# A change to a kernel

A Trainium2 kernel in Tile. Each change is traced through the code before it is run; then its result is given, and at the end why.

## The inputs

From the reference program:

~~~python
kernel_name = 'mk_flamingo_gated_d4_seqx_r4_de1ee5'
~~~

The reference program's inputs, by name, type and shape:

~~~text
x: float32 [8, 256, 256]
ctx_1024: float32 [8, 256, 256]
mask_Bx1xSxS2_ik1: int32 [8, 1, 256, 256]
g_xattn: float32 [4]
g_ffn: float32 [4]
L0_ffn_routing_token: float32 [256]
L0_ffn_light_gamma: float32 [256]
L0_ffn_light_w1: float32 [256, 128]
L0_ffn_light_b1: float32 [128]
L0_ffn_light_w2: float32 [128, 256]
L0_ffn_light_b2: float32 [256]
L0_ffn_heavy_gamma: float32 [256]
L0_ffn_heavy_w1: float32 [256, 1024]
L0_ffn_heavy_b1: float32 [1024]
L0_ffn_heavy_w2: float32 [1024, 256]
L0_ffn_heavy_b2: float32 [256]
L1_xattn_Wq: float32 [256, 256]
L1_xattn_bq: float32 [256]
L1_xattn_Wk: float32 [256, 256]
L1_xattn_bk: float32 [256]
L1_xattn_Wv: float32 [256, 256]
L1_xattn_bv: float32 [256]
L1_xattn_Wo: float32 [256, 256]
L1_xattn_bo: float32 [256]
L1_ffn_Wr: float32 [256, 8]
L1_ffn_W1: float32 [8, 256, 1024]
L1_ffn_b1: float32 [8, 1024]
L1_ffn_W2: float32 [8, 1024, 256]
L1_ffn_b2: float32 [8, 256]
L2_xattn_W_q: float32 [256, 256]
L2_xattn_W_k: float32 [256, 256]
L2_xattn_W_v: float32 [256, 256]
L2_xattn_W_o: float32 [256, 256]
L2_xattn_b_o: float32 [256]
L2_ffn_norm_weight: float32 [256]
L2_ffn_gate_w: float32 [8, 256]
L2_ffn_w1: float32 [8, 512, 256]
L2_ffn_b1: float32 [8, 512]
L2_ffn_w2: float32 [8, 256, 512]
L2_ffn_b2: float32 [8, 256]
L3_xattn_Wq: float32 [256, 256]
L3_xattn_bq: float32 [256]
L3_xattn_Wkv: float32 [256, 512]
L3_xattn_bkv: float32 [512]
L3_xattn_Wo: float32 [256, 256]
L3_xattn_bo: float32 [256]
L3_ffn_w1: float32 [1024, 256]
L3_ffn_conv_w: float32 [1024, 1, 3]
L3_ffn_conv_b: float32 [1024]
L3_ffn_w2: float32 [256, 1024]
~~~

## The kernel

This version passes the check below. Parts that the changes do not touch are left out, as marked.

~~~python
from contextlib import ExitStack
import concourse.bass as bass
import concourse.tile as tile
from concourse import mybir
from concourse.masks import make_identity
from concourse._compat import with_exitstack
F32 = mybir.dt.float32
BF16 = mybir.dt.bfloat16
I32 = mybir.dt.int32
AF = mybir.ActivationFunctionType
ALU = mybir.AluOpType
AX = mybir.AxisListType
P = 128
B, S, D = 8, 256, 256
NH, DK = 16, 16
T = B * S
NT = T // P
DC = D // P
BLK = 512
NB = T // BLK
TPB = BLK // P
NE = 8
NTL = 2 * T // P + NE - 1
NEG = -(2.0**100)
WSETS = 3
PER = -(-NTL // WSETS)
EARLY = 2
LAG, AHEAD, VLAG = 15, 3, 1
QP = (0, 1, 0, 1, 2, 0, 1)
KP = (0, 1, 1, 0, 0, 2, 2)
RND = 12582912.0
@with_exitstack
def kernel_body(ctx: ExitStack, tc: tile.TileContext, a: dict, out: bass.AP):
    nc = tc.nc
    const = ctx.enter_context(tc.tile_pool(name="const", bufs=1))
    xpool = ctx.enter_context(tc.tile_pool(name="xpool", bufs=1))
    awpool = ctx.enter_context(tc.tile_pool(name="awpool", bufs=1))
    keep = ctx.enter_context(tc.tile_pool(name="keep", bufs=1))
    work = ctx.enter_context(tc.tile_pool(name="work", bufs=2))
    small = ctx.enter_context(tc.tile_pool(name="small", bufs=4))
    ps_s = ctx.enter_context(tc.tile_pool(name="ps_s", bufs=3, space=bass.MemoryType.PSUM))
    ps_t = ctx.enter_context(tc.tile_pool(name="ps_t", bufs=2, space=bass.MemoryType.PSUM))
    ps_o = ctx.enter_context(tc.tile_pool(name="ps_o", bufs=1, space=bass.MemoryType.PSUM))
    ps_m = ctx.enter_context(tc.tile_pool(name="ps_m", bufs=2, space=bass.MemoryType.PSUM))
    dram = ctx.enter_context(tc.tile_pool(name="dram", bufs=1, space=bass.MemoryType.DRAM))
# ... lines 46 to 48 left out
    for b in range(B):
        for i in range(2):
            t = 2 * b + i
            xt = xpool.tile([P, D], F32, tag=f"x{t}", name=f"x{t}")
            x.append(xt)
# ... lines 54 to 61 left out
    HC = P // DK
# ... lines 63 to 74 left out
    before = const.tile([P, P], F32, tag="before", name="before")
# ... lines 76 to 79 left out
    tg = const.tile([P, 8], F32, tag="tg", name="tg")
    nc.scalar.activation(tg, graw, AF.Tanh)
    def load(name, shape, src):
        t = const.tile(shape, F32, tag=name, name=name)
        nc.scalar.dma_start(t, src)
        return t
    def row(name):
        t = small.tile([1, D], F32, tag="row", name=f"row_{name}", bufs=1)
# ... lines 88 to 91 left out
    def stats(tiles, name):
        n = len(tiles)
        st = small.tile([P, TPB, 6], F32, tag="lnst", name=f"lnst_{name}")
        mv = small.tile([P, TPB, 2], F32, tag="lnmv", name=f"lnmv_{name}")
        for i, t in enumerate(tiles):
# ... lines 97 to 100 left out
    def rsqrt(v, c, op, n, name):
        ve = small.tile([P, TPB], F32, tag="rsv", name=f"rsv_{name}")
        nc.vector.tensor_scalar(ve[:, :n], v, c, None, op)
        rs = small.tile([P, TPB], F32, tag="rsr", name=f"rsr_{name}")
        nc.gpsimd.tensor_tensor(rs[:, :n], ve[:, :n], nhalf[:, :n], ALU.pow)
        return rs
    def layernorm(tiles, dst, name):
        mv, rs = stats(tiles, name)
        for i, t in enumerate(tiles):
            nc.vector.tensor_scalar(
                dst[:, i, :], x[t], mv[:, i, 0:1], rs[:, i : i + 1], ALU.subtract, ALU.mult
# ... lines 112 to 115 left out
    def mm(out, lhsT, rhs, start, stop):
        pin(nc.tensor.matmul(
            out, lhsT=lhsT, rhs=rhs, start=start, stop=stop, skip_group_check=True
        ))
    def turn(out, in_, idn):
        pin(nc.tensor.transpose(out, in_, idn))
    def split(dst, src, tmp, engine):
        engine.tensor_copy(dst[0], src)
        engine.tensor_tensor(tmp, src, dst[0], ALU.subtract)
        engine.tensor_copy(dst[1], tmp)
        engine.tensor_tensor(dst[2], tmp, dst[1], ALU.subtract)
    kkeep = [
        keep.tile([P, HC, DC, S], BF16, tag=f"ks{k}", name=f"kstack_{k}") for k in range(EARLY)
    ]
    vkeep = [
        keep.tile([P, 2, NH, 2 * DK], F32, tag=f"va{k}", name=f"va_{k}") for k in range(EARLY)
    ]
    def ones_of(engine, ks, va):
        engine.memset(ks[96:P], 1.0)
        engine.memset(va[:, :, :, DK : DK + 1], 1.0)
        engine.memset(va[:, :, :, DK + 1 :], 0.0)
    def attention(layers):
        stacks, vas = {}, []
        pool = None
        lay = {}
        def setup(l):
            y = lay[l] = {"bq": None, "bk": None}
            for n in "qkvo":
                w = awpool.tile([P, DC, D], F32, tag=f"w{n}", name=f"w{n}{l}")
                nc.sync.dma_start(w, a[f"L{l}_w{n}"].rearrange("(c p) o -> p c o", p=P))
                y[n] = w
            bv = None
            if l in (1, 3):
                y["bq"] = load(f"bq{l}", [P, DC], a[f"L{l}_bq"])
                nc.vector.tensor_scalar(y["bq"], y["bq"], 1.0 / DK**0.5, None, ALU.mult)
                y["bk"] = load(f"bk{l}", [P, DC], a[f"L{l}_bk"])
                bv = load(f"bv{l}", [P, DC], a[f"L{l}_bv"])
            bo = row(f"L{l}_bo")
# ... lines 154 to 160 stand in the diff
            y["gb"] = keep.tile([P, D], F32, tag="gb", name=f"gb{l}")
            nc.vector.tensor_scalar(y["gb"], pb, tg[:, l : l + 1], None, ALU.mult)
        def stack(src, s, j):
            n = f"{s}{layers[0]}_{j}"
            pc = keep.tile([P, 3, DC * S], BF16, tag="pc", name=f"pc_{n}", bufs=2)
            r = keep.tile([P, DC * S], F32, tag="res", name=f"res_{n}")
            split(
                [pc[:, k] for k in range(3)], src.rearrange("p c s -> p (c s)"), r,
                nc.gpsimd if j and pool is not None else nc.vector,
            )
            dr = dram.tile([3, P, DC * S], BF16, tag=f"{s}dr", name=f"dr_{n}", bufs=2)
            nc.sync.dma_start(dr.rearrange("i p n -> p i n"), pc)
            st = stacks[s][j % 3].rearrange("r h c s -> r (h c s)")
            rows = dr.rearrange("i (d h) n -> (i d) (h n)", h=HC)
            part, k = QP if s == "q" else KP, 0
            while k < NS:
                e = k + 1
                while e < NS and part[e] == part[e - 1] + 1:
                    e += 1
                nc.sync.dma_start(
                    st[k * DK : e * DK], rows[part[k] * DK : (part[e - 1] + 1) * DK]
                )
                k = e
            return stacks[s][j % 3]
        ops = {}
        def prep(j, l, b):
            n = f"{l}_{b}"
            o = ops[j] = {"l": l, "b": b}
            def begin():
                if j < 3 and (j >= EARLY or l == 0):
                    ones_of(nc.vector if j < EARLY else nc.gpsimd, stacks["k"][j], vas[j])
                o["nm"] = pool.tile([P, 2, NH], F32, tag="nm", name=f"nm_{n}", bufs=3)
            def context():
                for i in range(2):
                    nc.sync.dma_start(x[2 * b + i], a["x"][b, i * P : (i + 1) * P, :])
                cx = pool.tile([P, 2, D], F32, tag="cx", name=f"cx_{n}", bufs=1)
                nc.sync.dma_start(cx, a["ctx_1024"][b].rearrange("(i p) d -> p i d", p=P))
                mk = pool.tile([P, 2, S], I32, tag="mk", name=f"mk_{n}", bufs=1)
# ... lines 199 to 204 left out
            def contextT():
# ... lines 206 to 214 left out
                ctxT.append(cT)
# ... lines 216 to 234 left out
            def norm():
                xn = work.tile([P, 2, D], F32, tag="xn2", name=f"xn_{n}")
                mv, rs = stats([2 * b, 2 * b + 1], f"a{n}")
                for i in range(2):
# ... lines 239 to 242 left out
                    nc.vector.tensor_scalar(
                        d_, x_, mv[:, i, 0:1], rs[:, i : i + 1], ALU.subtract, ALU.mult
# ... lines 245 to 266 left out
            def proj(s, oc):
                if oc == 0:
                    o["p"] = bank(ps_m, "m", f"p{s}_{n}").rearrange("p (c s) -> p c s", c=DC)
                    o["t"] = keep.tile([P, DC, S], F32, tag=f"{s}T", name=f"{s}T_{n}")
                src = o["xs"] if s == "q" else ctxT[b]
                for c in range(DC):
                    mm(
                        o["p"][:, oc, :], lay[l][s][:, c, oc * P : (oc + 1) * P], src[:, c, :],
                        c == 0, c == DC - 1,
                    )
                bias = lay[l][f"b{s}"]
                scale = 1.0 / DK**0.5 if s == "q" else 1.0
                dst = o["t"][:, oc, :]
                if bias is not None:
                    nc.scalar.activation(
                        dst, o["p"][:, oc, :], AF.Identity, bias=bias[:, oc : oc + 1], scale=scale
                    )
                elif s == "q":
                    nc.scalar.mul(dst, o["p"][:, oc, :], scale)
                else:
                    nc.scalar.copy(dst, o["p"][:, oc, :])
                if oc:
                    o[f"{s}s"] = stack(o["t"], s, j)
            def vals(i):
                if i == 0:
                    o["p"] = bank(ps_m, "m", f"pv_{n}").rearrange("p (i d) -> p i d", i=2)
                for c in range(DC):
                    mm(
                        o["p"][:, i, :], ctxT[b][:, c, i * P : (i + 1) * P], lay[l]["v"][:, c, :],
                        c == 0, c == DC - 1,
                    )
                nc.scalar.copy(
                    vas[j % 3][:, i, :, 0:DK], o["p"][:, i, :].rearrange("p (h d) -> p h d", d=DK)
                )
            if l == 0:
                return [
                    (-3, begin), (-3, context), (-2, norm), (3, normT), (4, contextT), (5, biasT),
                    (6, contextV),
                ]
            kv = [
                (4, lambda: proj("k", 0)), (5, lambda: proj("k", 1)),
# ... lines 308 to 314 stand in the diff
                (2, lambda: proj("q", 0)), (3, lambda: proj("q", 1)),
            ] + kv
        pT, po, oS = {}, {}, {}
        def scores(u):
            j, h = divmod(u, NH)
            c, hh = divmod(h, HC)
            o = ops[j]
            l = o["l"]
            sc = bank(ps_s, "s", f"sc_{layers[0]}_{u}").rearrange("p (i k) -> p i k", i=2)
            for i in range(2):
                mm(
                    sc[:, i, :], o["qs"][:NR, hh, c, i * P : (i + 1) * P], o["ks"][:NR, hh, c, :],
                    i == 0, l > 0 and i == 1,
                )
            if l == 0:
                mm(sc, identb, o["bias"], False, True)
            nm = nc.vector.tensor_reduce(o["nm"][:, :, h], sc, AX.X, ALU.max, negate=True)
            if u - LAG in hold:
                pin(nm)
        def parts(j, c):
            n = f"{layers[0]}_{j}_{c}"
            o = ops[j]
            o["mp", c] = pool.tile([P, 2, 3, HC], BF16, tag="mp", name=f"mp_{n}", bufs=3)
            r = pool.tile([P, 2, HC], F32, tag="mr", name=f"mr_{n}")
            split(
                [o["mp", c][:, :, k] for k in range(3)], o["nm"][:, :, c * HC : (c + 1) * HC], r,
                nc.vector,
            )
        def rows(j, c):
            n = f"{layers[0]}_{j}_{c}"
            o = ops[j]
            pn = bank(ps_m, "m", f"pn_{n}").bitcast(BF16)[: 3 * HC, :S]
            for i in range(2):
                turn(
                    pn[:, i * P : (i + 1) * P],
                    o["mp", c][:, i].rearrange("p k h -> p (k h)"), identb,
                )
            mt = pool.tile([3 * HC, S], BF16, tag="mt", name=f"mt_{n}", bufs=3)
# ... lines 353 to 369 left out
        def values(j, g):
# ... lines 371 to 373 left out
            ps = [pT.pop(j * NH + 4 * g + i) for i in range(4)]
# ... lines 375 to 382 left out
            if g % 2:
                nc.scalar.copy(oS[j][:, g - 1 : g + 1, :], po.pop(j))
        def finish(j, l, b):
            gate = tg[:, l : l + 1]
            def sums(i):
# ... lines 388 to 392 left out
                rd = small.tile([P, NH, 1], F32, tag="rd", name=f"rd_{n}")
                nc.vector.reciprocal(rd, acc[:, :, DK : DK + 1])
                o = pool.tile([P, D], F32, tag="o", name=f"o_{n}")
                nc.vector.tensor_tensor(
                    o.rearrange("p (h d) -> p h d", d=DK), acc[:, :, 0:DK],
                    rd.to_broadcast([P, NH, DK]), ALU.mult,
                )
                if l == 0:
                    xt = x[2 * b + i]
                    nc.vector.scalar_tensor_tensor(xt, o, gate, xt, ALU.mult, ALU.add)
                ops[j]["o", i] = o
            def back(i):
                n = f"{l}_{b}_{i}"
                o = ops[j]["o", i]
                pm = bank(ps_m, "m", f"pm_{n}")
                for c in range(DC):
                    turn(pm[:, c * P : (c + 1) * P], o[:, c * P : (c + 1) * P], ident)
                oT = pool.tile([P, D], F32, tag="oT", name=f"oT_{n}")
                nc.scalar.copy(oT, pm[:, :D])
                ops[j]["oT", i] = oT
            def out(i):
                xt, oT = x[2 * b + i], ops[j]["oT", i]
                py = bank(ps_m, "m", f"py_{l}_{b}_{i}")[:, :D]
                for c in range(DC):
                    mm(py, oT[:, c * P : (c + 1) * P], lay[l]["o"][:, c, :], c == 0, c == DC - 1)
                nc.vector.scalar_tensor_tensor(xt, py, gate, xt, ALU.mult, ALU.add)
            steps = (sums, back, out) if l else (sums,)
            return [
                (5 + 2 * k + i, lambda f=f, i=i: f(i))
                for k, f in enumerate(steps) for i in range(2)
            ]
        jobs = [(l, b) for l in layers for b in range(B)]
        NU = len(jobs) * NH
        todo, early = {}, []
        def plan(at, f, *args):
            todo.setdefault(at, []).append(lambda: f(*args))
        for j, (l, b) in enumerate(jobs):
            if l and b == 0:
# ... lines 431 to 437 stand in the diff
                at = NH * j + HC * c + HC - LAG
                plan(at, parts, j, c)
                plan(at + 2, rows, j, c)
            for at, f in finish(j, l, b):
                plan(NH * (j + 1) + at, f)
        def own(s, k):
            return pool.tile([P, HC, DC, S], BF16, tag=f"{s}s{k}", name=f"{s}stack{layers[0]}_{k}", bufs=1)
        stacks["k"] = list(kkeep)
        vas += vkeep
        hold = set()
        def run(pool_, extra=(), ahead=()):
            nonlocal pool
            pool = pool_
            for at, f in ahead:
                plan(at, f)
                hold.add(at)
            stacks["k"] += [own("k", k) for k in range(EARLY, 3)]
            stacks["q"] = [own("q", k) for k in range(3)]
            vas.extend(
                pool.tile(
                    [P, 2, NH, 2 * DK], F32, tag=f"va{k}", name=f"va{layers[0]}_{k}", bufs=1
                )
                for k in range(EARLY, 3)
            )
            for at, f in extra:
                plan(at, f)
            for u in range(min(todo), max(max(todo), NU + VLAG + 4) + 1):
                if 0 <= u + LAG < NU:
                    scores(u + LAG)
                if 0 <= u < NU:
                    probs(u)
                v = u - VLAG - 4
                if 0 <= v < NU and v % 4 == 0:
                    values(v // NH, v % NH // 4)
                for f in todo.pop(u, ()):
                    f()
        return early, run
# ... lines 475 to 478 left out
    def sumsq(xn, name):
        n = xn.shape[1]
        ss = small.tile([P, TPB], F32, tag="ss", name=f"ss_{name}")
# ... lines 482 to 485 left out
    def turn_pair(src, name):
        pv = bank(ps_m, "m", f"pt_{name}").rearrange("p (c s) -> p c s", c=DC)
        for i in range(2):
            for c in range(DC):
                turn(pv[:, c, i * P : (i + 1) * P], src[:, i, c * P : (c + 1) * P], ident)
        return pv
    def ffn0(pool):
        NL, NHV = 128, 1024
        nh = (NL + NHV) // P
        w = {}
        def load_weights():
            w1 = pool.tile([P, DC, NL + NHV], F32, tag="f0w1", name="f0w1", bufs=1)
            w2 = pool.tile([P, nh, D], F32, tag="f0w2", name="f0w2", bufs=1)
# ... lines 499 to 512 left out
            b1 = const.tile([P, nh], F32, tag="f0b1", name="f0b1")
# ... lines 514 to 516 left out
            for k, n in enumerate(("light", "heavy")):
                nc.scalar.dma_start(b2[:, k, :], a[f"L0_ffn_{n}_b2"].partition_broadcast(P))
            nc.vector.tensor_tensor(b2[:, 0, :], b2[:, 0, :], b2[:, 1, :], ALU.add)
            nc.vector.tensor_scalar(b2[:, 0, :], b2[:, 0, :], tg[:, 4:5], None, ALU.mult)
# ... lines 521 to 526 left out
        def element(b):
            n, o = f"f0_{b}", {}
            tiles = [2 * b, 2 * b + 1]
            def norm():
                xn = o["xn"] = normed(tiles, n)
                rn = rsqrt(sumsq(xn, n), 1e-24, ALU.max, 2, f"rn{n}")
                for i, t in enumerate(tiles):
# ... lines 534 to 540 left out
            def hidden():
                o["h"] = []
                for hc in range(nh):
# ... lines 544 to 549 left out
                    h = pool.tile([P, S], F32, tag="f0h", name=f"h_{n}_{hc}", bufs=nh)
# ... lines 551 to 553 left out
                    o["h"].append(h)
            def out(i):
                t = tiles[i]
                py = bank(ps_m, "m", f"y_{n}_{i}")[:, :D]
                for hc, h in enumerate(o["h"]):
                    mm(
                        py, h[:, i * P : (i + 1) * P], w["w2"][:, hc, :], hc == 0, hc == nh - 1
                    )
                nc.vector.scalar_tensor_tensor(x[t], py, tg[:, 4:5], x[t], ALU.mult, ALU.add)
            at = NH * (b + 1)
            return [
                (at + 7, norm), (at + 14, normT), (at + 16, hidden),
                (at + 18, lambda: out(0)), (at + 20, lambda: out(1)),
            ]
        return [(-LAG, load_weights)] + [q for b in range(B) for q in element(b)]
    def logits(l, pool, lg, xd, at0):
        w = {}
        def load_weights():
            wr = w["wr"] = load(f"wr{l}", [P, DC, NE], a[f"L{l}_ffn_wr"])
            if l == 2:
                nw = w["nw"] = load("nw", [P, DC], a["L2_ffn_norm_weight"])
                for c in range(DC):
                    nc.vector.tensor_scalar(
                        wr[:, c, :], wr[:, c, :], nw[:, c : c + 1], None, ALU.mult
                    )
        def block(blk):
            n, o = f"f{l}_{blk}", {}
            tiles = range(blk * TPB, (blk + 1) * TPB)
            def norm():
                xn = o["xn"] = normed(tiles, n)
                if l == 2:
                    ss = sumsq(xn, n)
                    nc.vector.tensor_scalar(ss, ss, 1.0 / D, None, ALU.mult)
                    rn = rsqrt(ss, 1e-6, ALU.add, TPB, f"rn{n}")
                    for i, t in enumerate(tiles):
                        nc.vector.scalar_tensor_tensor(
                            x[t], xn[:, i, :], tg[:, 6:7], x[t], ALU.mult, ALU.add
                        )
                        nc.vector.tensor_scalar(
                            xn[:, i, :], xn[:, i, :], rn[:, i : i + 1], None, ALU.mult
                        )
                nc.sync.dma_start(
                    xd.rearrange("(t p) d -> p t d", p=P)[:, blk * TPB : (blk + 1) * TPB, :], xn
                )
                o["xT"] = pool.tile([P, DC, BLK], F32, tag="fxT", name=f"xT_{n}", bufs=1)
            def normT(g):
                nc.scalar.copy(
                    o["xT"][:, :, g * S : (g + 1) * S],
                    turn_pair(o["xn"][:, 2 * g : 2 * g + 2, :], f"{n}_{g}"),
                )
            def out():
                pl = bank(ps_m, "m", f"pl{n}")[:, : TPB * NE].rearrange("p (t e) -> p t e", e=NE)
                for i in range(TPB):
                    for c in range(DC):
                        mm(
                            pl[:, i, :], o["xT"][:, c, i * P : (i + 1) * P], w["wr"][:, c, :],
                            c == 0, c == DC - 1,
                        )
                nc.vector.tensor_copy(lg[:, blk * TPB : (blk + 1) * TPB, :], pl)
            at = at0 + NH * (2 * blk + 2)
            return [
                (at + 11, norm), (at + 19, lambda: normT(0)), (at + 20, lambda: normT(1)),
                (at + 22, out),
            ]
        return w, [(at0, load_weights)] + [q for blk in range(NB) for q in block(blk)]
    def route(pool, scratch, lg, gate, l):
        shape = [P, NT, NE]
        em = em8[:, None, :].to_broadcast(shape)
        def tmp(tag, s=shape):
            home = {"one1": pool, "one2": pool, "wa": keep, "wb": keep}.get(tag, scratch)
            return home.tile(s, F32, tag=f"rt_{tag}", name=f"rt{l}_{tag}", bufs=1)
        def best(src, k):
            m = tmp(f"m{k}", [P, NT, 1])
            nc.vector.tensor_reduce(m, src, AX.X, ALU.max)
            eq = tmp(f"eq{k}")
            nc.vector.tensor_tensor(eq, src, m.to_broadcast(shape), ALU.is_equal)
            nc.vector.tensor_tensor(eq, eq, em, ALU.mult)
            first = tmp(f"first{k}", [P, NT, 1])
            nc.vector.tensor_reduce(first, eq, AX.X, ALU.min)
            one = tmp(f"one{k}")
            nc.vector.tensor_tensor(one, em, first.to_broadcast(shape), ALU.is_equal)
            return m, one
        m1, one1 = best(lg, 1)
        rest = tmp("rest")
        nc.vector.scalar_tensor_tensor(rest, one1, -3.0e38, lg, ALU.mult, ALU.add)
        m2, one2 = best(rest, 2)
        e = tmp("e", [P, NT, 1])
        nc.vector.tensor_tensor(e, m2, m1, ALU.subtract)
# ... lines 642 to 650 left out
    def slots(l, pool, scratch, one1, one2):
        shape = [P, NT, NE]
        def tmp(tag, s=shape, dt=F32):
            home = {"toki": pool, "wrow": pool, "si1": keep, "si2": keep}.get(tag, scratch)
            return home.tile(s, dt, tag=f"sl_{tag}", name=f"sl{l}_{tag}", bufs=1)
# ... lines 656 to 666 left out
        while k <= NT:
# ... lines 668 to 676 left out
        nc.vector.tensor_scalar(nt_, nt_, RND, RND, ALU.add, ALU.subtract)
        run, k = nt_, 1
        while k < NE:
            nxt = tmp(f"run{k}", [P, NE])
            nc.vector.tensor_copy(nxt[:, :k], run[:, :k])
            nc.vector.tensor_tensor(nxt[:, k:], run[:, k:], run[:, : NE - k], ALU.add)
            run, k = nxt, 2 * k
        start = tmp("start", [P, NE])
        nc.vector.tensor_tensor(start, run, nt_, ALU.subtract)
        n = WSETS * PER
        ge = tmp("ge", [P, n, NE])
        nc.vector.tensor_tensor(
            ge,
            iot[:, :n][:, :, None].to_broadcast([P, n, NE]),
            run[:, None, :].to_broadcast([P, n, NE]),
# ... lines 692 to 694 left out
        nc.vector.tensor_reduce(te, ge, AX.X, ALU.add)
# ... lines 696 to 698 left out
        same = tmp("same", [P, WSETS, PER - 1])
# ... lines 700 to 710 left out
        ptok = bank(ps_m, "m", f"tok{l}")[:, : 2 * NTL]
        out = []
        for n, one in ((1, one1), (2, one2)):
# ... lines 714 to 716 left out
            nc.vector.tensor_reduce(kk, pick, AX.X, ALU.add)
            nc.vector.tensor_tensor(
                pick, one, start[:, None, :].to_broadcast(shape), ALU.mult
            )
            jj = tmp(f"jj{n}", [P, NT])
            nc.vector.tensor_reduce(jj, pick, AX.X, ALU.add)
            q = tmp(f"q{n}", [P, NT])
            nc.vector.tensor_scalar(q, kk, 1.0 / P, 0.5 / P - 0.5, ALU.mult, ALU.add)
            nc.vector.tensor_scalar(q, q, RND, RND, ALU.add, ALU.subtract)
# ... lines 726 to 732 left out
            out.append(si)
# ... lines 734 to 740 left out
            aa = tmp("aa", [P, NT, NTL])
            nc.vector.tensor_tensor(
                aa,
                iot[:, None, :NTL].to_broadcast([P, NT, NTL]),
                jj[:, :, None].to_broadcast([P, NT, NTL]),
                ALU.is_equal,
            )
            ab = tmp(f"ab{n}", [P, NT, 2, NTL], BF16)
            nc.vector.tensor_tensor(
                ab[:, :, 0, :], aa, iot[:, :NT][:, :, None].to_broadcast([P, NT, NTL]), ALU.mult
            )
            nc.vector.tensor_scalar(ab[:, :, 1, :], aa, prow, None, ALU.mult)
            for t in range(NT):
                nc.tensor.matmul(
                    ptok,
                    lhsT=rr[:, t, :],
                    rhs=ab[:, t, :, :].rearrange("p a j -> p (a j)"),
# ... lines 758 to 760 left out
        tp = tmp("tp", [P, NTL])
        nc.vector.tensor_copy(tp, ptok[:, NTL:])
        tok = tmp("tok", [P, NTL])
        nc.vector.scalar_tensor_tensor(tok, ptok[:, :NTL], float(P), tp, ALU.mult, ALU.add)
        toki = tmp("toki", [P, NTL], I32)
        nc.vector.tensor_copy(toki, tok)
        return toki, wrow, out[0], out[1]
    def gather(dst, src, rows, **kw):
        return nc.gpsimd.indirect_dma_start(
            out=dst, out_offset=None, in_=src,
            in_offset=bass.IndirectOffsetOnAxis(ap=rows, axis=0), **kw,
        )
    def experts(l, pool, xd, chosen, rows, nh, scale, early):
        one1, one2, wa, wb = chosen
        toki, wrow, s1, s2 = rows
        yd = dram.tile([NTL * P, D], F32, name=f"yd{l}")
        n1 = DC * nh * P
        xg, w1, w2, hs = {}, {}, {}, {}
        wsets = [
            (
                pool.tile([P, n1 + nh], F32, tag=f"w1e{k}", name=f"w1e{l}_{k}", bufs=1),
                pool.tile([P, nh * D], F32, tag=f"w2e{k}", name=f"w2e{l}_{k}", bufs=1),
# ... lines 783 to 785 left out
        def fetch(j):
            xg[j] = pool.tile([P, D], F32, tag="xg", name=f"xg{l}_{j}", bufs=4)
            gather(xg[j], xd[:, :], toki[:, j : j + 1])
# ... lines 789 to 794 left out
        def first(j):
            pv = bank(ps_m, "m", f"ptg{l}_{j}")[:, : DC * P].rearrange("p (c s) -> p c s", c=DC)
            x_ = xg.pop(j)
# ... lines 798 to 806 left out
            h = pool.tile([P, nh, P], F32, tag="hg", name=f"hg{l}_{j}", bufs=2)
            w = w1[j]
            for g in range(nh // 4):
                ph = bank(ps_s, "s", f"phg{l}_{j}_{g}").rearrange("p (k s) -> p k s", k=4)
                for k in range(4):
                    hc = 4 * g + k
                    for c in range(DC):
                        lo = c * nh * P + hc * P
                        nc.tensor.matmul(
                            ph[:, k, :], lhsT=w[:, lo : lo + P], rhs=xT[:, c, :],
                            start=(c == 0), stop=(c == DC - 1),
                        )
                for k in range(4):
                    hc = 4 * g + k
                    nc.scalar.activation(
                        h[:, hc, :], ph[:, k, :], AF.Gelu, bias=w[:, n1 + hc : n1 + hc + 1]
                    )
            hs[j] = h
        def second(j):
            py = bank(ps_t, "t", f"yg{l}_{j}")[:, :D]
            h = hs.pop(j)
            for hc in range(nh):
                nc.tensor.matmul(
                    py, lhsT=h[:, hc, :], rhs=w2[j][:, hc * D : (hc + 1) * D],
                    start=(hc == 0), stop=(hc == nh - 1),
                )
            ys = pool.tile([P, D], F32, tag="ysb", name=f"ysb{l}_{j}", bufs=3)
            nc.vector.tensor_copy(ys, py)
            nc.sync.dma_start(yd[j * P : (j + 1) * P, :], ys)
        order = [
            j for i in range(PER) for j in range(i, WSETS * PER, PER) if j < NTL
        ]
        for j in order[:2]:
            fetch(j)
        cg = pool.tile([P, NT, NE], F32, tag="cg", name=f"cg{l}", bufs=1)
        shape = [P, NT, NE]
        nc.vector.tensor_tensor(one1, one1, wa.to_broadcast(shape), ALU.mult)
        nc.vector.tensor_tensor(one2, one2, wb.to_broadcast(shape), ALU.mult)
        nc.vector.tensor_tensor(cg, one1, one2, ALU.add)
        b2 = load(f"f{l}b2", [NE, D], a[f"L{l}_ffn_b2"])
        cT = {}
        def biasT(t):
            pc = bank(ps_m, "m", f"pc{l}_{t}")
            nc.tensor.transpose(pc[:NE, :P], cg[:, t, :], ident)
            cT[t] = small.tile([NE, P], F32, tag="cT", name=f"cT{l}_{t}")
            nc.scalar.copy(cT[t], pc[:NE, :P])
        def bias(t):
# ... lines 854 to 860 stand in the diff
            if k:
                second(order[k - 1])
            if k < NT:
# ... lines 864 to 875 stand in the diff
            ]
            g = []
            def fetched():
                for k, (t, s, w) in enumerate(rows):
                    g.append(keep.tile([P, D], F32, tag="yg", name=f"yg{l}_{b}_{k}", bufs=4))
                    gather(g[k], yd[:, :], s[:, t : t + 1])
            def added():
                for k, (t, s, w) in enumerate(rows):
                    pin(nc.vector.scalar_tensor_tensor(
                        x[t], g[k], w[:, t, :], x[t], ALU.mult, ALU.add
                    ))
# ... lines 887 to 924 stand in the diff
                m = w[f"m{n}"] = const.tile([P, 1], F32, tag=f"wm{n}", name=f"wm{n}")
# ... lines 926 to 949 stand in the diff
            for i in range(TPB):
                mm(
                    pb[:, i * P : (i + 1) * P], cols[:, i : i + 1].to_broadcast([P, P]), ident,
# ... lines 953 to 959 stand in the diff
                xn = o["xn"] = normed(tiles, n)
                am = o["am"] = small.tile([P, TPB], F32, tag="am", name=f"am_{n}")
                nc.vector.tensor_reduce(am, xn, AX.X, ALU.max, apply_absolute_value=True)
                nc.vector.tensor_scalar(am, am, 1e-5, None, ALU.max)
                qs = small.tile([P, TPB], F32, tag="qs", name=f"qs_{n}")
                nc.vector.reciprocal(qs, am)
                nc.vector.tensor_scalar(qs, qs, 127.0, None, ALU.mult)
                nc.vector.tensor_scalar(am, am, w["m1"], 1.0 / 127.0, ALU.mult, ALU.mult)
                for i in range(TPB):
                    nc.vector.tensor_scalar(
                        xn[:, i, :], xn[:, i, :], qs[:, i : i + 1], 127.0, ALU.mult, ALU.min
                    )
                nc.vector.tensor_scalar(xn, xn, -128.0, RND, ALU.max, ALU.add)
                o["xqT"] = pool.tile([P, DC, BLK], BF16, tag="f3xT", name=f"xqT_{n}", bufs=1)
                o["y"], o["q"] = hbuf(f"h_{n}"), []
            def normT(g):
                nc.vector.tensor_scalar(
                    o["xqT"][:, :, g * S : (g + 1) * S],
                    turn_pair(o["xn"][:, 2 * g : 2 * g + 2, :], f"{n}_{g}"), RND, None,
                    ALU.subtract,
                )
            def scale():
                o["dq"] = pool.tile([P, BLK], F32, tag="f3dq", name=f"dq_{n}", bufs=1)
                nc.scalar.copy(o["dq"], across(o["am"], f"dq_{n}"))
            def hidden(hc):
                ph = bank(ps_m, "m", f"ph_{n}_{hc}")
                for c in range(DC):
                    mm(
                        ph, w["q1"][:, c, hc * P : (hc + 1) * P], o["xqT"][:, c, :],
                        c == 0, c == DC - 1,
                    )
                hp = pool.tile([P, 2, S + 2], F32, tag="f3hp", name=f"hp_{n}_{hc}", bufs=2)
                nc.gpsimd.memset(hp[:, :, 0:1], 0.0)
                nc.gpsimd.memset(hp[:, :, S + 1 : S + 2], 0.0)
                nc.vector.tensor_tensor(
                    hp[:, :, 1 : S + 1], ph.rearrange("p (b s) -> p b s", b=2),
                    o["dq"].rearrange("p (b s) -> p b s", b=2), ALU.mult,
# ... lines 997 to 1006 left out
                if blk == NB - 1:
# ... lines 1008 to 1017 left out
            def largest():
                mx = o["dq"]
                pt = bank(ps_m, "m", f"pmx_{n}").rearrange("p (i s) -> p i s", i=TPB)
                for i in range(TPB):
                    nc.vector.tensor_reduce(
                        mx[:, i * P : (i + 1) * P],
                        o["y"][:, :, i * P : (i + 1) * P].rearrange("p h s -> p s h"),
                        AX.X, ALU.max, apply_absolute_value=True,
                    )
                for i in range(TPB):
                    turn(pt[:, i, :], mx[:, i * P : (i + 1) * P], ident)
                ym = o["ym"] = small.tile([P, TPB], F32, tag="ym", name=f"ym_{n}")
                nc.vector.tensor_reduce(ym, pt, AX.X, ALU.max)
                nc.vector.tensor_scalar(ym, ym, 1e-5, None, ALU.max)
                ysc = o["ysc"] = small.tile([P, TPB], F32, tag="ysc", name=f"ysc_{n}")
                nc.vector.reciprocal(ysc, ym)
                nc.vector.tensor_scalar(ysc, ysc, 127.0, None, ALU.mult)
                nc.vector.tensor_scalar(ym, ym, w["m2g"], None, ALU.mult)
            def spread():
                o["yb"] = pool.tile([P, BLK], F32, tag="f3yb", name=f"yb_{n}", bufs=1)
                nc.scalar.copy(o["yb"], across(o["ysc"], f"yb_{n}"))
            def quantize(hc):
                y = o["y"][:, hc, :]
                nc.gpsimd.tensor_tensor(y, y, o["yb"], ALU.mult)
                nc.gpsimd.tensor_scalar(y, y, 127.0, -128.0, ALU.min, ALU.max)
                q = pool.tile([P, BLK], BF16, tag="f3qy", name=f"qy_{n}_{hc}", bufs=nh)
                nc.vector.tensor_scalar(q, y, RND, RND, ALU.add, ALU.subtract)
                o["q"].append(q)
            def out_(i):
                t = tiles[i]
                py = bank(ps_m, "m", f"y_{n}_{i}")[:, :D]
                for hc in range(nh):
                    mm(
                        py, o["q"][hc][:, i * P : (i + 1) * P], w["q2"][:, hc, :],
                        hc == 0, hc == nh - 1,
                    )
                nc.vector.scalar_tensor_tensor(
                    x[t], py, o["ym"][:, i : i + 1], x[t], ALU.mult, ALU.add
                )
                nc.sync.dma_start(out[t // 2, t % 2 * P : (t % 2 + 1) * P, :], x[t])
            at = NH * (2 * blk + 2)
            plan = [
                (11, norm), (19, lambda: normT(0)), (20, lambda: normT(1)), (21, scale),
                (30, lambda: silu(0)), (31, lambda: silu(1)), (36, largest), (38, spread),
            ]
            for hc in range(nh):
                plan += [
                    (22 + hc, lambda hc=hc: hidden(hc)), (40 + hc, lambda hc=hc: quantize(hc))
# ... lines 1066 to 1074 stand in the diff
                chosen = route(pool, tmp, lg, gate, l)
                rows = slots(l, pool, tmp, chosen[0], chosen[1])
            with tc.tile_pool(name=f"f{l}", bufs=1) as tiles:
                return experts(l, tiles, xd, chosen, rows, nh, scale, early)
    lg = [work.tile([P, NT, NE], F32, tag="lg", name=f"lg{l}", bufs=1) for l in (1, 2)]
    xd = [dram.tile([T, D], F32, name=f"xd{l}") for l in (1, 2)]
    with tc.tile_pool(name="r1", bufs=2) as pool:
        w, pieces = logits(1, pool, lg[0], xd[0], NH * B)
        early, run = attention((0, 1))
        run(pool, ffn0(pool) + pieces)
    early, run = attention((2,))
    ahead = moe(1, 8, lg[0], xd[0], tg[:, 5:6], early)
    with tc.tile_pool(name="r2", bufs=2) as pool:
# ... lines 1088 to 1096 stand in the diff
    def cols(v):
        v = v.reshape(*v.shape[:-1], v.shape[-1] // P, P)
        return np.moveaxis(v, -1, 0)
    def chunks(w):
        return w.reshape(DC, P, -1).transpose(1, 0, 2)
    order = np.arange(D).reshape(DC, P // DK, DK).transpose(0, 2, 1).reshape(-1)
    r = {k: g[k] for k in ("x", "ctx_1024", "mask_Bx1xSxS2_ik1", "g_xattn", "g_ffn")}
    r["ctx_1024"] = r["ctx_1024"][:, :, order]
    for k in ("light_w1", "light_w2", "heavy_w1", "heavy_w2", "light_b2", "heavy_b2"):
        r[f"L0_ffn_{k}"] = g[f"L0_ffn_{k}"]
    for k in ("light_gamma", "heavy_gamma", "light_b1", "heavy_b1"):
        r[f"L0_ffn_{k}"] = cols(g[f"L0_ffn_{k}"])
    for n in "qkvo":
        r[f"L1_w{n}"] = g[f"L1_xattn_W{n}"].T
        r[f"L2_w{n}"] = g[f"L2_xattn_W_{n}"]
    r["L3_wq"], r["L3_wo"] = g["L3_xattn_Wq"], g["L3_xattn_Wo"]
    r["L3_wk"], r["L3_wv"] = g["L3_xattn_Wkv"][:, :D], g["L3_xattn_Wkv"][:, D:]
    for l, bk, bv in (
        (1, g["L1_xattn_bk"], g["L1_xattn_bv"]),
        (3, g["L3_xattn_bkv"][:D], g["L3_xattn_bkv"][D:]),
    ):
        r[f"L{l}_bq"], r[f"L{l}_bk"] = cols(g[f"L{l}_xattn_bq"][order]), cols(bk[order])
        r[f"L{l}_bv"] = cols(bv)
    for l in (1, 2, 3):
        for n in "qk":
            r[f"L{l}_w{n}"] = r[f"L{l}_w{n}"][:, order]
        for n in "kv":
            r[f"L{l}_w{n}"] = r[f"L{l}_w{n}"][order]
    r["L1_bo"], r["L2_bo"], r["L3_bo"] = g["L1_xattn_bo"], g["L2_xattn_b_o"], g["L3_xattn_bo"]
    r["L1_ffn_wr"] = chunks(g["L1_ffn_Wr"])
    r["L2_ffn_norm_weight"] = cols(g["L2_ffn_norm_weight"])
    r["L2_ffn_wr"] = chunks(g["L2_ffn_gate_w"].T)
    for l, w1, w2 in (
        (1, g["L1_ffn_W1"], g["L1_ffn_W2"]),
        (2, g["L2_ffn_w1"].transpose(0, 2, 1), g["L2_ffn_w2"].transpose(0, 2, 1)),
    ):
        first = w1.reshape(NE, DC, P, -1).transpose(0, 2, 1, 3).reshape(NE * P, -1)
        b1 = g[f"L{l}_ffn_b1"].reshape(NE, -1, P).transpose(0, 2, 1).reshape(NE * P, -1)
# ... lines 1135 to 1141 left out
def _build(shapes):
    import concourse.bacc as bacc
    nc = bacc.Bacc("TRN2", target_bir_lowering=False, num_devices=1)
    a = {
        k: nc.dram_tensor(f"in_{k}", v.shape, mybir.dt.from_np(v.dtype), kind="ExternalInput").ap()
# ... lines 1147 to 1158 left out
~~~

## The check

Each version is built for the chip and then run in the instruction-level simulator with its race detector on. The run must end, and the outputs must be finite and agree with the reference within bounds. A version can fail by a data race, a semaphore race, a deadlock, NaN or inf, wrong values, a read of memory that it has not written, or a refusal by the build. The simulator fills memory that was never written with NaN and refuses most reads of bytes that still belong to an earlier tile. Tile gives a tile its slot at its first write; tiles of one tag take their slots in the order in which the code first writes them, while other ready work may be reordered; a deadlock over slots is found when the kernel is built. The race detector takes semaphore waits and drains, with what follows from them, as order. Queue order serves between TensorE's matmuls and transposes, except in the row-tile case below; on another engine it does not order a compute instruction's write after an earlier compute instruction's read, whatever the distance. It also counts as data races, when nothing orders them, two engines on one PSUM bank and 32-partition quadrant, reads included; two matmuls from different row tiles of one tiling mode into one bank and quadrant; and two Pool instructions in which different Q7 cores both read or both write the same 16 partitions, the cores being counted from each operand's start partition. A wait on an engine's compute instruction covers its earlier compute instructions. Most reads of SBUF or PSUM bytes last written under another tensor's name are refused, padding included.

## Change 1, to the kernel above

~~~diff
--- before.py
+++ after.py
@@ -154,7 +154,7 @@
             pb = bank(ps_m, "m", f"pgb{l}")[:, :D]
             if bv is not None:
                 for c in range(DC):
-                    bvb = keep.tile([P, P], F32, tag="bvb", name=f"bvb{l}_{c}")
+                    bvb = keep.tile([P, P], F32, tag="bvb", name=f"bvb{l}_{c}", bufs=2)
                     nc.vector.tensor_copy(bvb, bv[:, c : c + 1].to_broadcast([P, P]))
                     mm(pb, bvb, y["o"][:, c, :], c == 0, False)
             mm(pb, ones[0:1, :], bo, bv is None, True)
@@ -308,7 +308,7 @@
                 (6, lambda: vals(0)), (7, lambda: vals(1)),
             ]
             if j < EARLY:
-                early.extend(f for _, f in kv)
+                early.extend((NTL - 11 + len(early) + i, f) for i, (_, f) in enumerate(kv))
                 kv = []
             return [
                 (-6, begin), (-5, norm), (0, normT),
@@ -431,7 +431,7 @@
                 if j:
                     plan(NH * (j - 2) - AHEAD - 6, setup, l)
                 else:
-                    early.append(lambda l=l: setup(l))
+                    early.append((NTL - 12, lambda l=l: setup(l)))
             for at, f in prep(j, l, b):
                 plan(NH * (j - 2) - AHEAD + at, f)
             for c in range(DC):
@@ -854,7 +854,7 @@
             pb = bank(ps_m, "m", f"pb{l}_{t}")[:, :D]
             nc.tensor.matmul(pb, lhsT=cT.pop(t), rhs=b2, start=True, stop=True)
             nc.vector.tensor_tensor(x[t], pb, x[t], ALU.add)
-        early = list(early)
+        early = sorted(early, key=lambda q: q[0])
         for k in range(NTL + 1):
             if k < NTL:
                 first(order[k])
@@ -864,12 +864,10 @@
                 biasT(k)
             if 0 < k <= NT:
                 bias(k - 1)
-            if k >= NTL - 12 and early:
-                early.pop(0)()
+            while early and early[0][0] <= k:
+                early.pop(0)[1]()
             if k + 2 < NTL:
                 fetch(order[k + 2])
-        for f in early:
-            f()
         def element(b):
             rows = [
                 (t, s, w) for t in (2 * b, 2 * b + 1) for s, w in ((s1, wa), (s2, wb))
@@ -887,38 +885,33 @@
             at = NH * (b - 2) - AHEAD
             return [(at - 16, fetched), (at - 7, added)]
         return [q for b in range(B) for q in element(b)]
-    def ffn3(pool):
+    def ffn3(home):
         nh = 8
         w = {}
         def hbuf(name):
-            return pool.tile([P, nh, BLK], F32, tag="f3h", name=name, bufs=1)
+            return home.tile([P, nh, BLK], F32, tag="f3h", name=name, bufs=1)
         def load_weights():
             w["cw"] = load("cw", [P, nh, 3], a["L3_ffn_conv_w"])
             w["cb"] = load("cb", [P, nh], a["L3_ffn_conv_b"])
             w["raw"] = hbuf("f3raw")
         def ternary(n, at):
-            ws, o = [], {}
+            o = {}
+            q = home.tile([P, DC * nh * P], BF16, tag=f"f3q{n}", name=f"f3q{n}")
+            if n == 1:
+                w["q1"] = q.rearrange("p (c o) -> p c o", c=DC)
+            else:
+                w["q2"] = q.rearrange("p (h o) -> p h o", h=nh)
             def fetch():
-                src = a[f"L3_ffn_w{n}"].rearrange("(c p) o -> p c o", p=P)
-                if n == 1:
-                    src = src.rearrange("p c (h o) -> p c h o", o=BLK)
-                else:
-                    src = src.rearrange("p (c h) o -> p c h o", h=2)
-                for k in range(4):
-                    t = w["raw"][:, 4 * (n - 1) + k, :]
-                    if n == 1:
-                        nc.sync.dma_start(t, src[:, k // 2, k % 2, :])
-                    else:
-                        nc.sync.dma_start(t.rearrange("p (h o) -> p h o", h=2), src[:, k])
-                    ws.append(t)
+                o["w"] = w["raw"][:, 4 * (n - 1) : 4 * n, :].rearrange("p k o -> p (k o)")
+                nc.sync.dma_start(
+                    o["w"].rearrange("p (c o) -> p c o", o=a[f"L3_ffn_w{n}"].shape[1]),
+                    a[f"L3_ffn_w{n}"].rearrange("(c p) o -> p c o", p=P),
+                )
             def total():
-                ab = small.tile([P, 4], F32, tag="wab", name=f"wab{n}")
-                for k, t in enumerate(ws):
-                    nc.vector.tensor_reduce(
-                        ab[:, k : k + 1], t, AX.X, ALU.add, apply_absolute_value=True
-                    )
                 o["ab"] = small.tile([P, 1], F32, tag="wab1", name=f"wab1{n}")
-                nc.vector.tensor_reduce(o["ab"], ab, AX.X, ALU.add)
+                nc.vector.tensor_reduce(
+                    o["ab"], o["w"], AX.X, ALU.add, apply_absolute_value=True
+                )
             def mean():
                 pm = bank(ps_m, "m", f"wsum{n}")[:, 0:1]
                 mm(pm, ones, o["ab"], True, True)
@@ -926,24 +919,20 @@
                 nc.vector.tensor_scalar(m, pm, 1.0 / (D * nh * P), 1e-5, ALU.mult, ALU.max)
                 o["rm"] = small.tile([P, 1], F32, tag="wrm", name=f"wrm{n}")
                 nc.vector.reciprocal(o["rm"], m)
-                q = o["q"] = pool.tile([P, DC * nh * P], BF16, tag=f"f3q{n}", name=f"f3q{n}", bufs=1)
-                if n == 1:
-                    w["q1"] = q.rearrange("p (c o) -> p c o", c=DC)
-                else:
-                    w["q2"] = q.rearrange("p (h o) -> p h o", h=nh)
+                if n == 2:
                     w["m2g"] = const.tile([P, 1], F32, tag="m2g", name="m2g")
                     nc.vector.tensor_scalar(
                         w["m2g"], m, tg[:, 7:8], 1.0 / 127.0, ALU.mult, ALU.mult
                     )
-            def third(k):
-                t = ws[k]
-                nc.gpsimd.tensor_scalar(t, t, o["rm"], 1.0, ALU.mult, ALU.min)
-                nc.gpsimd.tensor_scalar(t, t, -1.0, RND, ALU.max, ALU.add)
-                nc.gpsimd.tensor_scalar(
-                    o["q"][:, k * BLK : (k + 1) * BLK], t, RND, None, ALU.subtract
-                )
-            return [(-LAG, fetch), (at, total), (at + 2, mean)] + [
-                (at + 4 + 4 * k, lambda k=k: third(k)) for k in range(4)
+            def quarter(k):
+                t = o["w"][:, k * BLK : (k + 1) * BLK]
+                nc.vector.tensor_scalar(t, t, o["rm"], 1.0, ALU.mult, ALU.min)
+                nc.vector.tensor_scalar(t, t, -1.0, RND, ALU.max, ALU.add)
+                nc.vector.tensor_scalar(
+                    q[:, k * BLK : (k + 1) * BLK], t, RND, None, ALU.subtract
+                )
+            return [(0, fetch), (at, total), (at + 1, mean)] + [
+                (at + 2 + k, lambda k=k: quarter(k)) for k in range(4)
             ]
         def across(cols, name):
             pb = bank(ps_m, "m", f"bc_{name}")
@@ -953,7 +942,7 @@
                     True, True,
                 )
             return pb
-        def block(blk):
+        def block(pool, blk):
             n, o = f"f3_{blk}", {}
             tiles = range(blk * TPB, (blk + 1) * TPB)
             def norm():
@@ -1066,9 +1055,9 @@
                 ]
             plan += [(49 + i, lambda i=i: out_(i)) for i in range(TPB)]
             return [(at + k, f) for k, f in plan]
-        return [(-LAG, load_weights)] + ternary(1, 2) + ternary(2, 22) + [
-            q for blk in range(NB) for q in block(blk)
-        ]
+        def pieces(pool):
+            return [q for blk in range(NB) for q in block(pool, blk)]
+        return [(0, load_weights)] + ternary(1, 8) + ternary(2, 16), pieces
     def moe(l, nh, lg, xd, gate, early, scale=None):
         with tc.tile_pool(name=f"c{l}", bufs=1) as pool:
             with tc.tile_pool(name=f"rt{l}", bufs=1) as tmp:
@@ -1088,9 +1077,11 @@
         w, pieces = logits(2, pool, lg[1], xd[1], 0)
         run(pool, pieces, ahead)
     early, run = attention((3,))
-    ahead = moe(2, 4, lg[1], xd[1], tg[:, 6:7], early, w["nw"])
-    with tc.tile_pool(name="r3", bufs=2) as pool:
-        run(pool, ffn3(pool), ahead)
+    with tc.tile_pool(name="f3w", bufs=1) as home:
+        weights, pieces = ffn3(home)
+        ahead = moe(2, 4, lg[1], xd[1], tg[:, 6:7], early + weights, w["nw"])
+        with tc.tile_pool(name="r3", bufs=2) as pool:
+            run(pool, pieces(pool), ahead)
 def _layout(inputs):
     import numpy as np
     g = {k: np.asarray(v) for k, v in inputs.items()}
~~~

### Trace

1. The hunks in order.
- a. `bvb` in pool `keep` gets `bufs=2`: one more [128,128] fp32 slot, 512 B per partition.
- b, c. Entries of `early` become (step, function) pairs: `setup` at `NTL - 12`, the kv steps at `NTL - 11 + len(early) + i`.
- d. `experts` sorts `early` and runs every entry whose step is at most k. The trailing `for f in early` loop is removed.
- e. `ffn3` takes `home` (new pool `f3w`, bufs=1). Tags `f3h`, `f3q1`, `f3q2` move there. `fetch` becomes one DMA per weight, `total` one reduce, and `third` on GpSimd becomes `quarter` on VectorE. The steps are renumbered.
- f. `block` takes `pool` as an argument; `ffn3` returns the weight steps and `pieces`.
- g. `f3w` opens before `moe(2, ...)` and encloses `r3`. The weight steps join `early`.

2. Steps of the `early` entries. NT = 16, NE = 8, NTL = 2·2048/128 + 7 = 39, so k runs 0..39. `setup` gets step 27. For j = 0, `len(early)` is 1 when the generator starts. Is it re-read as the list grows? `extend` of a generator appends each item before it asks for the next, and `len(early)` stands in the element expression, so it is evaluated per item. For j = 0:
- i = 0: 28+1+0 = 29
- i = 1: 28+2+1 = 31
- i = 2: 28+3+2 = 33
- i = 3: 28+4+3 = 35

For j = 1 the length starts at 5:
- i = 0, `proj("k", 0)`: 28+5+0 = 33
- i = 1, `proj("k", 1)`: 28+6+1 = 35
- i = 2, `vals(0)`: 28+7+2 = 37
- i = 3, `vals(1)`: 28+8+3 = 39

Does the removal of the trailing loop drop an entry? The largest step is 39, and at k = 39 `early[0][0] <= k` holds, so all nine entries run. The old code ran them at k = 27..35, one per trip.

3. Order after the stable sort: setup (27), j0 proj k0 (29), j0 proj k1 (31), j0 vals0 then j1 proj k0 (33), j0 vals1 then j1 proj k1 (35), j1 vals0 (37), j1 vals1 (39). Jobs 0 and 1 now interleave, which the old order did not do. Each job has its own dict `o = ops[j]`, so `o["p"]` of job 0 is not replaced by job 1. Within a job the order k0, k1, v0, v1 is kept. Tag `kT` in `keep` has one slot: j0 writes it at 29 and 31, and `stack` reads it at 31 through `split`. j1 first writes it at 33, after those readers. No cycle forms on `kT`, `res` or `pc`.

4. PSUM pool `ps_m` has bufs=2, and every use passes the tag "m" to `bank` (its body is left out). Two early tiles now stay open across trips at once. The first writes around the overlap, in code order:
- k = 33: `first(order[33])` writes `ptg` A. j0 `vals(0)` writes `pv_3_0` = B, columns i = 0. j1 `proj("k", 0)` writes `pk_3_1` = C, oc = 0.
- k = 34: `first(order[34])` writes `ptg` D.
- k = 35: `first(order[35])` writes `ptg` E. Then j0 `vals(1)` writes B at i = 1, and j1 `proj("k", 1)` writes C at oc = 1.

A is released once its copy into `xT` is done, so B and C take the two slots. B is released only after `vals(1)` and its `nc.scalar.copy(vas[j % 3][:, i, :, 0:DK], ...)`. C is released only after `proj("k", 1)`. D needs a slot and both are held.

5. Can the scheduler move the second halves of B or C ahead of D? They are not first writes, so the tag order does not bind them. Their inputs `ctxT[b]`, `lay[l]["v"]` and `lay[l]["k"]` are ready after `setup`, and `kT` of j1 already has its slot. Neither depends on data from D or E. What could bind them is `mm`, which wraps each matmul in `pin(...)`; the body of `pin` is left out. The lines of `first` that write `pv` (798 to 806) are also left out, so whether they use the pinned `turn` or a bare `nc.tensor.transpose` cannot be read. The printed matmuls of `first`, `second`, `biasT` and `bias` are all bare `nc.tensor` calls. Among the printed pinned instructions the code order is vals0(j0), proj0(j1), vals1(j0), proj1(j1), and that chain needs just two slots, B and C. With D outside it, vals1(j0) is ready work that may be reordered, it runs, B is released, and D proceeds. The printed lines show no edge from D to vals1. The same overlap occurs in `moe(1, ...)` for layer 2.

6. Shapes of the new `fetch`. `raw` is [128, 8, 512] fp32; half of it flattens to 2048 elements, and k and o are adjacent. For n = 1, w1 is [256, 1024], viewed [p, 2, 1024]; flat index c·1024+o equals the old chunk k = 2c+h. For n = 2, w2 is [1024, 256], viewed [p, 8, 256]; row chunk 2c+h at offset (2c+h)·256 equals the old `src[:, k]`. Both match `q1` (c o) and `q2` (h o). The DMA is fp32 to fp32 on the sync queue with 128 partitions, so there is no cast.

7. Order of the weight steps. The list is `early + weights`; at step 0 the stable sort gives `load_weights`, fetch 1, fetch 2, so `w["raw"]` exists before `fetch` reads it. For n = 1: total 8, mean 9, quarters 10..13. For n = 2: total 16, mean 17, quarters 18..21. `total` reads all 2048 elements before `quarter` overwrites them in place, on one engine, and Tile emits the wait for that write after read. Each `q` is written in full, 4·512 = 2048 bf16, before `hidden` or `out_` reads it. `wrm` and `wab1` have four slots and two tiles. `wsum` is a "m" tile written and read within one trip. The arithmetic on VectorE is fp32, and adding RND then subtracting it rounds as before. The pointer scalar `o["rm"]` starts at partition 0, like `t`.

8. Tag `f3h` has one slot. `raw` is released after quarter 3 of n = 2 at k = 21; the first `hbuf(f"h_{n}")` is written in `hidden`, inside `r3`, much later. Four blocks then follow as before. No cycle.

9. Space. `f3w` holds 16 KiB + 2·4 KiB = 24 KiB, now live beside the pools of layer 2's `moe`. There nh = 4: each weight set is (1028 + 1024)·4 B, about 8 KiB, against about 16 KiB at nh = 8. Three sets save about 24 KiB, `hg` saves 4 KiB more, so this phase stays under layer 1's, which fits. The scratch `rt2` is live while the 24 KiB of expert sets are not; its total cannot be formed from the printed lines. During `r3` the 24 KiB merely moved from `r3` to `f3w`. `bvb` adds 512 B.

10. `bvb` with two slots: c = 0 and c = 1 take separate slots, each written by `tensor_copy` before its `mm`. Nothing else changes.

11. Weighing. No entry is dropped, the weight layout is preserved, and so is the arithmetic but for the order of the sum in `total`, and space holds as far as it can be summed. The riskiest place is the overlap at k = 33..35, where `pv_3_0` and `pk_3_1` hold both "m" slots while `ptg` waits. It is closed by `if i == 0: o["p"] = bank(...)`, which makes `vals(1)` a later write to a held tile, free to run early. A pinned transpose in the unprinted part of `first` would close a cycle and give a deadlock at build. On the printed lines the forecast is a pass, with deadlock the main alternative.

Verdict before the run: it passes the check (chance of passing: 52 in 100).

### Result

The version deadlocked.

~~~text
DeadlockException: Deadlock detected!
Tile wq3_13070 (needed by I-13071, InstDMACopy from kernel.py::145) is waiting for a slot of tag 'wq' of pool 'awpool' (bufs=1); all of that tag's slots are held by wq2_8126.
Tile wk3_13072 (needed by I-13073, InstDMACopy from kernel.py::145) is waiting for a slot of tag 'wk' of pool 'awpool' (bufs=1); all of that tag's slots are held by wk2_8128.
Tile wv3_13074 (needed by I-13075, InstDMACopy from kernel.py::145) is waiting for a slot of tag 'wv' of pool 'awpool' (bufs=1); all of that tag's slots are held by wv2_8130.
Tile wo3_13076 (needed by I-13077, InstDMACopy from kernel.py::145) is waiting for a slot of tag 'wo' of pool 'awpool' (bufs=1); all of that tag's slots are held by wo2_8132.
Tile xg1_38_8677 (needed by I-8680, InstDMACopy from kernel.py::769) is waiting for a slot of tag 'xg' of pool 'f1' (bufs=4); all of that tag's slots are held by xg1_12_8549, xg1_24_8432, xg1_25_8623, xg1_37_8495.
Tile ptg1_24_8505 (needed by I-8506, InstMatmult from kernel.py::799) is waiting for a slot of tag 'm' of pool 'ps_m' (bufs=2); all of that tag's slots are held by pk_2_1_8490, pv_2_0_8486.
If the tiles on a line above must be live at the same time, raise bufs= for their tag or give some of them another tag.
  line 1147, in kernel: nc = _build(arrays)
  line 1141, in _build: with tile.TileContext(nc) as tc:
~~~

## Trying a fix

Step 4 found this, and step 5 wrongly released it. `pk_2_1` and `pv_2_0` hold both "m" slots while `ptg1_24`, `order[34]`, waits. The `wq3` to `wo3` and `xg1_38` lines likely follow. A list, built before `extend` grows `early`, keeps each pair closed before the next opens.

~~~diff
--- before.py
+++ after.py
@@ -309,5 +309,5 @@
             ]
             if j < EARLY:
-                early.extend((NTL - 11 + len(early) + i, f) for i, (_, f) in enumerate(kv))
+                early.extend([(NTL - 11 + len(early) + i, f) for i, (_, f) in enumerate(kv)])
                 kv = []
             return [
~~~

The list fixes the length at 1 and then 5, so the steps become 29 to 32 and 33 to 36, all within 39. At most one early pair stays open across a trip, leaving one "m" slot for `ptg`, as before the change. The weight steps end at 21 and do not meet them. What remains is a fault the deadlock hid, such as a slightly different rounding of the weight mean. That looks unlikely. Chance of passing: 86 in 100.

The patched version passed the check.

The pass confirms that steps 29 to 32 and 33 to 36 clear the deadlock, and that nothing hidden behind it fails the check; the patched version was not run on a chip. The patch cures the fault and adds no order beyond closing each pair first. It gives up only the two-trip spacing and the interleaving of the two jobs. The same line serves both `moe` calls. Hunks a and e to g were not tested alone.

## Why change 1 failed

The rule comes from the code and the message: three tiles overlap in code order on two slots, and the matmuls that would free a slot come after the one that waits. What kept them from moving ahead is not named; `pin`, whose body is left out, may be the reason. Before the change, `early.pop(0)()` ran one entry per trip, so at most one early tile stayed open across a trip.

On a chip. The build stops while the instructions are being ordered, so no program exists and nothing reaches a chip.

The trace in hindsight. Steps 2 to 4 count correctly, and step 4 reached the fault: "D needs a slot and both are held." Step 5 dismissed it: "vals1(j0) is ready work that may be reordered, it runs, B is released". That rests on the absence of a printed edge while `mm` visibly wraps those matmuls in `pin`. `pin` may have kept `vals(1)` behind `ptg`.

Step 11's claim that `if i == 0: o["p"] = bank(...)` closes the risk is not borne out; that line opens the tile that stays held across trips. Whether its condition, a pinned transpose in `first`, held is not shown: the message places the waiting instruction at kernel.py::799, apparently inside `first`, but that line is not printed. Steps 4 and 11 name `pv_3_0` and `pk_3_1`, but the same overlap is met first in layer 2, as the end of step 5 allows.

To carry over. When a change renumbers deferred steps, count in code order the tiles of each tag that stay open between steps. If they fill `bufs` and a new tile of that tag is first written before the instructions that free them, treat it as a deadlock unless those instructions are shown neither to depend on that tile nor to be bound behind it, as `pin` may bind them.
